# A change to a kernel

A Trainium2 kernel in raw Bass. Each change is traced through the code before it is run; then its result is given, and at the end why.

## The inputs

From the reference program:

~~~python
kernel_name = 'mk_macaron_d1_jaxref_r4_a535d3'
~~~

The reference program's inputs, by name, type and shape:

~~~text
L0_attn_x: float32 [1, 4096, 256]
L0_attn_WQ: float32 [16, 16, 256]
L0_attn_WK: float32 [16, 16, 256]
L0_attn_WV: float32 [16, 16, 256]
L0_attn_WO: float32 [16, 256, 16]
L0_ffn_W_exp: float32 [256, 1024]
L0_ffn_b_exp: float32 [1024]
L0_ffn_up_weights: float32 [10, 512, 2, 2]
L0_ffn_up_bias: float32 [1024]
L0_ffn_down_weights: float32 [10, 512, 2, 2]
L0_ffn_W_con: float32 [1024, 256]
L0_ffn_b_con: float32 [256]
L0_ffn_down_bias: float32 [256]
~~~

## The kernel

This version passes the check below. Parts that the changes do not touch are left out, as marked.

~~~python
import concourse.bass as bass
from concourse import mybir
from contextlib import ExitStack
f32 = mybir.dt.float32
bf16 = mybir.dt.bfloat16
ALU = mybir.AluOpType
ACT = mybir.ActivationFunctionType
AX = mybir.AxisListType
S, D, H, DH = 4096, 256, 16, 16
HID, STAGES = 1024, 10
P = 128
TILE = 512
NT = S // TILE
NB = S // P
BT = TILE // P
DK = D // P
HB = HID // P
INNER = 7
DV = DH + 1
PARTS = 3
GROUPS = 6
SC = GROUPS * DH
SM = SC + PARTS
EPS = 1e-5
CH = [(j, c) for j in range(NT - 1, -1, -1) for c in range(j, -1, -1)]
NCH = len(CH)
LAST = {j: max(n for n, (a, _) in enumerate(CH) if a == j) for j in range(NT)}
NMX = NCH * BT
MX0 = [[(CH.index((j, c)), qs) for c in range(j, -1, -1) for qs in range(BT)] for j in range(NT)]
MX0_START = [sum(len(m) for m in MX0[:j]) for j in range(NT)]
H_AHEAD = 6
MX0_ALL = [i for m in MX0 for i in m]
MX0_FIRST = (BT - 1) * BT
SLICE = 6 * 16
LAG = 2
SB_AT, SA_AT = 2, 28
TB_AT, TA_AT = 4, 30
Q32 = 32
def w_offset(s):
    return 32 * (2 ** s - 1)
MX0_ALONE = MX0_START[NT - 2] + MX0_FIRST
W_LEN = w_offset(INNER)
INNER_DMAS = sum(min(HB, P // 2 ** (s + 1)) for s in range(INNER))
def program(nc, x, w_exp_t, up_w, up_b, down_w, w_con, b_con, down_b, wq, wk, wv, wo, out):
    ctx = ExitStack()
    with ctx:
        def sb(name, shape, dt=f32):
            return ctx.enter_context(nc.sbuf_tensor(name, shape, dt))
        def sem(name):
            return ctx.enter_context(nc.semaphore(name))
        X = sb("X", [P, NB, D])
        OA = sb("OA", [P, NB, D])
        V = sb("V", [P, NB, H, DV])
        QK = sb("QK", [P, 4 * S // 2])
        PG = sb("PG", [P, HB, TILE])
        PB = [[PG[:, 4 * i + 2 * k:4 * i + 2 * k + 2, :] for k in range(2)] for i in range(2)]
        SEL = sb("SEL", [P, Q32])
        VH = sb("VH", [P, NB, DV])
        MU = sb("MU", [P, DK, HID])
        MD = sb("MD", [P, HB, D])
        WQ, WK, WV, WO = (sb(n, [P, DK, D]) for n in ("WQ", "WK", "WV", "WO"))
        XN = sb("XN", [P, BT, D])
        XT = sb("XT", [P, DK, TILE])
        G = PG
        SP3 = [sb(f"SP{i}", [P, PARTS, TILE], bf16) for i in range(2)]
        REST = [sb(f"REST{i}", [P, TILE]) for i in range(2)]
        XN2A, XT2A = (OA[:, 4 * i:4 * i + 4, :] for i in range(2))
        OTS = XT[:, 0, :]
        OS = XN[:, 0, 0:P]
        MASK = sb("MASK", [P, TILE + 3 * P], bf16)
        ident = sb("ident", [P, P])
# ... lines 72 to 74 left out
        DU = sb("DU", [P, 3, 4, 4])
        DD = sb("DD", [P, 3, 4, 4])
        UB = sb("UB", [P, HB])
        GB = sb("GB", [P, HB])
        OB = sb("OB", [P, D])
        OB2 = REST[0][:, 0:D]
        BNS = sb("BNS", [P, NB, 6])
        LN = sb("LN", [P, 4, NB])
        MEAN = sb("MEAN", [P, NB])
        RSTD = sb("RSTD", [P, NB])
        MXP = sb("MXP", [P, NB, NT])
        NEGM = sb("NEGM", [P, 3, NB // 2])
        MP = sb("MP", [P, 2, PARTS, NB // 2], bf16)
        MROW = [sb(f"MROW{i}", [PARTS * NB // 2, P], bf16) for i in range(2)]
        RC = sb("RC", [P, BT])
        PS = ctx.enter_context(nc.psum_tensor("PS", [P, 8 * 512], f32))
        def bank(b, n=512):
            return PS[:, b * 512:b * 512 + n]
        def y_bank(b):
            return bank(6 + b % 2, D)
        TURNS = []
# ... lines 96 to 98 left out
        def turn_bank(kind, i):
            return 2 + TURNS.index((kind, i)) % 3
        def before_in_bank(kind, i):
            n = TURNS.index((kind, i))
            return TURNS[n - 3] if n >= 3 else None
        def qk(i):
            return QK[:, i * (S // 2):(i + 1) * (S // 2)].bitcast(bf16)
# ... lines 106 to 108 left out
        CK, CQ, NK, NQ = (qk(i) for i in range(4))
        oa = OA[:, :, :].rearrange("p a b -> p (a b)")
        vv = V[:, :, :, :].rearrange("p a b c -> p (a b c)")
        g_ = G[:, :, :].rearrange("p a b -> p (a b)")
        def fold_scratch(t):
            o = W_LEN
            return dict(w=t[:, 0:o], a=[t[:, o:o + 1024], t[:, o + 1024:o + 2048]],
                        xa=t[:, o + 2048:o + 2560], xb=t[:, o + 2560:o + 3072], t=t[:, o + 3072:o + 4096])
        FU, FD = fold_scratch(oa), fold_scratch(vv)
        BW = D + 1
        WE = g_[:, 0:HB * BW].rearrange("p (b d) -> p b d", b=HB)
        WC = [t[:, :, :].rearrange("p a b -> p (a b)") for t in (XN, XT)]
        T0 = QK[:, 0:HB * BW].rearrange("p (b d) -> p b d", b=HB)
        T1 = QK[:, HB * BW:2 * HB * BW].rearrange("p (b d) -> p b d", b=HB)
        TT = QK[:, 2 * HB * BW:3 * HB * BW].rearrange("p (b d) -> p b d", b=HB)
        AT = g_[:, 2560:2560 + 1024]
        def wc_block(b):
            return WC[b // 4][:, (b % 4) * D:(b % 4 + 1) * D]
        scratch = {n: nc.dram_tensor(f"{n}_parts", [PARTS, H * DH, S], bf16).ap() for n in "qk"}
        const_rdy, beta_rdy, dve_seq, pool_seq = sem("const_rdy"), sem("beta_rdy"), sem("dve_seq"), sem("pool_seq")
        in_up, in_down, in_we, in_wc, in_d, in_proj, in_bias = (
            sem(n) for n in ("in_up", "in_down", "in_we", "in_wc", "in_d", "in_proj", "in_bias"))
        x_in = [sem(f"x_in{t}") for t in range(NT)]
        a_up, a_down = sem("a_up"), sem("a_down")
        fold_ps, fold_ev, mix_a, mix_v, mu_ps, mu_ev = (
            sem(n) for n in ("fold_ps", "fold_ev", "mix_a", "mix_v", "mu_ps", "mu_ev"))
        at_ps, at_ev, md_ps, md_ev, gb_rdy, ob_rdy = (
            sem(n) for n in ("at_ps", "at_ev", "md_ps", "md_ev", "gb_rdy", "ob_rdy"))
        bns_done, ln_step, var_rdy, std_rdy = sem("bns_done"), sem("ln_step"), sem("var_rdy"), sem("std_rdy")
        xn_rdy, tr_ps, xt_rdy, xb_rdy = sem("xn_rdy"), sem("tr_ps"), sem("xt_rdy"), sem("xb_rdy")
# ... lines 139 to 157 left out
        FREE_Y, FREE_H, FREE_QK, FREE_REST, FREE_V, FREE_MX, FREE_O, FREE_PB = 2, 4, 4, 2, 2, 2, 1, 2
        def seq_f(t):
            return 2 * t - 1 if t else 0
        def seq_p(t):
            return 2 * t + 2 if t < NT - 1 else 2 * NT - 1
        def seq_w(t):
            return 2 * NT + 2 * t
        def seq_f2(t):
            return 2 * NT + 2 * t + 1
        def y_w(t):
            return NT + 2 * t - 1
        def y_f2(t):
            return NT + 2 * t + 2
        Y_W0, Y_LAST = NT, 3 * NT - 1
        def mx0_beside(t):
            late = [(t - 2, i) for i in range(MX0_FIRST, len(MX0[t - 2]))] if t >= 2 else []
            soon = [(t - 1, i) for i in range(min(MX0_FIRST, len(MX0[t - 1])))] if 1 <= t < NT else []
            return late, soon
        x_v = x.rearrange("(t b p) d -> t p b d", p=P, b=BT)
        out_v = out.rearrange("(t b p) d -> t p b d", p=P, b=BT)
        def tile_blocks(t):
            return bass.ds(t * BT, BT) if not isinstance(t, int) else slice(t * BT, (t + 1) * BT)
        def block_at(t, b):
            return bass.ds(t * BT + b, 1) if not isinstance(t, int) else slice(t * BT + b, t * BT + b + 1)
# ... lines 182 to 191 left out
                def over_o(t):
                    return t.rearrange("p (b c) -> p b c", b=HB).unsqueeze(2).to_broadcast([P, HB, 2, n])
# ... lines 194 to 199 left out
        A_FINAL = (INNER - 1) % 2
        def mix_steps(down):
            order = (9, 8, 7) if down else (7, 8, 9)
            wt = DD if down else DU
            for k, s in enumerate(order):
                t = 2 ** (s - INNER)
                for b in range(HB):
                    bit = (b // t) & 1
                    pb = (b // (2 * t)) * t + b % t
                    ia, ib = (bit, 2 + bit) if down else (2 * bit, 2 * bit + 1)
                    yield k, b, b & ~t, b | t, wt[:, s - INNER, pb, ia:ia + 1], wt[:, s - INNER, pb, ib:ib + 1]
        def mix_src(down, k, b):
            if k == 0 and down:
                return wc_block(b)
            w = D if down else BW
            return (T0, T1)[k % 2][:, b, 0:w]
        def mix_dst(down, k, b):
            w = D if down else BW
            return (T1, T0)[k % 2][:, b, 0:w]
        def slot(h, s):
            return (h, s) if s < NCH else (h + 1, s - NCH)
        def tiles_ending(n):
            return [j for j in range(NT) if LAST[j] == n]
        def chain(h, s):
            hh, n = (h, s - 2) if s >= 2 else (h - 1, s - 2 + NCH)
            return [(hh, j) for j in tiles_ending(n)]
        block = ctx.enter_context(nc.Block())
        @block.sync
        def _(sp):
            for i in range(2):
                sp.sem_inc(parts_out[i], 16)
            def inner_weights(src, dst, s, sig):
                n = 2 ** s
                hi = P // (2 * n)
                o = w_offset(s)
                d = dst[:, o:o + HB * n * 4].rearrange("p (b c) -> p b c", b=HB)
                w = src[s].rearrange("(b h c) e -> h b (c e)", b=HB, h=hi)
                if hi <= HB:
                    for k in range(hi):
                        sp.dma_start(d[2 * n * k:2 * n * (k + 1)], w[k:k + 1].to_broadcast([2 * n, HB, n * 4])
                                     ).then_inc(sig, 16)
                else:
                    for b in range(HB):
                        sp.dma_start(d[:, b, :], w[:, b, :].unsqueeze(1).to_broadcast([hi, 2 * n, n * 4])
                                     ).then_inc(sig, 16)
            for s in range(INNER):
                inner_weights(up_w, FU["w"], s, in_up)
            sp.dma_start(WE[:, :, :], w_exp_t.rearrange("(b p) d -> p b d", p=P)).then_inc(in_we, 16)
            for w, d in ((up_w, DU), (down_w, DD)):
                sp.dma_start(d[:, :, :, :], w[INNER:STAGES].rearrange("s (g p) e -> p s g e", p=P)).then_inc(in_d, 16)
            sp.dma_start(UB[:, :], up_b).then_inc(in_d, 16)
            sp.dma_start(OB[:, :], b_con.rearrange("(o d) -> o d", o=1).to_broadcast([P, D])).then_inc(in_bias, 16)
            sp.dma_start(OB2[:, :], down_b.rearrange("(o d) -> o d", o=1).to_broadcast([P, D])).then_inc(in_bias, 16)
            for t in range(NT):
                sp.dma_start(X[:, t * BT:(t + 1) * BT, :], x_v[t]).then_inc(x_in[t], 16)
            for s in range(INNER):
                inner_weights(down_w, FD["w"], s, in_down)
            for i in range(2):
                sp.dma_start(WC[i].rearrange("p (b d) -> p b d", d=D),
                             w_con[i * 512:(i + 1) * 512, :].rearrange("(b p) d -> p b d", p=P)).then_inc(in_wc, 16)
            for d, w in ((WQ, wq), (WK, wk), (WV, wv), (WO, wo)):
                sp.dma_start(d[:, :, :], w.rearrange("(k p) n -> p k n", p=P)).then_inc(in_proj, 16)
            def load_slice(kt, qt, h, j, sig):
                ts = slice(j * TILE, (j + 1) * TILE)
                hs = bass.ds(h * DH, DH) if not isinstance(h, int) else slice(h * DH, (h + 1) * DH)
                def part(name, p0, n, rep):
                    s = scratch[name][p0:p0 + n, hs, ts]
                    return s.to_broadcast([rep, DH, TILE]) if rep > 1 else s
                for dst, name, r0, p0, n, rep in (
                        (kt, "k", 0, 0, 3, 1), (kt, "k", 3, 0, 2, 1), (kt, "k", 5, 0, 1, 1),
                        (qt, "q", 0, 0, 1, 3), (qt, "q", 3, 1, 1, 2), (qt, "q", 5, 2, 1, 1)):
                    g = max(n, rep)
                    if dst is not None:
                        sp.dma_start(dst[r0 * DH:(r0 + g) * DH, ts], part(name, p0, n, rep)).then_inc(sig, 16)
# ... lines 274 to 285 left out
            def load_m(i, g):
                sp.wait_ge(mt_ev, i + 1)
                half = NB // 2
                c0 = (1 - g) * (S // 2)
                for p in range(PARTS):
                    sp.dma_start(CQ[SC + p:SC + p + 1, c0:c0 + S // 2], MROW[g][p * half:(p + 1) * half, :]
                                 ).then_inc(m_ld[g], 16)
# ... lines 293 to 326 left out
        def _(pool):
            seq = [0]
            def link(ins):
                seq[0] += 1
                ins.then_inc(pool_seq, 1)
                pool.wait_ge(pool_seq, seq[0])
            link(nc.gpsimd.memset(ident[:, :], 0.0))
            nc.gpsimd.affine_select(out=ident[:, :], in_=ident[:, :], compare_op=ALU.not_equal, fill=1.0, base=0,
                                    pattern=[[-1, P]], channel_multiplier=1).then_inc(const_rdy, 1)
            link(nc.gpsimd.memset(MASK[:, :], 0.0))
# ... lines 337 to 340 left out
            link(nc.gpsimd.tensor_tensor(SEL[:, :], SEL[:, :], ident[:, 2 * Q32:3 * Q32], ALU.add))
            nc.gpsimd.tensor_tensor(SEL[:, :], SEL[:, :], ident[:, 3 * Q32:4 * Q32], ALU.add).then_inc(const_rdy, 1)
            link(nc.gpsimd.memset(FD["a"][1][:, 0:HB], 1.0))
            pool.wait_ge(beta_rdy, 1)
# ... lines 345 to 347 left out
            def add_bias(t, n):
                pool.wait_ge(xn_rdy, n + 1)
                nc.gpsimd.tensor_tensor(X[:, tile_blocks(t), :], X[:, tile_blocks(t), :],
                                        OB[:, :].unsqueeze(1).to_broadcast([P, BT, D]), ALU.add).then_inc(xb_rdy, 1)
# ... lines 352 to 357 left out
            def copy_v(h, j, done):
                pool.wait_ge(pv_done, done + FREE_PB)
                pool.sem_inc(passed[0], 1)
                hs = slice(h, h + 1) if isinstance(h, int) else bass.ds(h, 1)
                nc.gpsimd.tensor_copy(VH[:, j * BT:(j + 1) * BT, :],
                                      V[:, j * BT:(j + 1) * BT, hs, :].rearrange("p b o v -> p b (o v)")
                                      ).then_inc(vh_rdy, 1)
# ... lines 365 to 391 left out
        def _(act):
# ... lines 393 to 399 left out
            def mix_a_side(down):
                for k, b, ia, ib, wa, wb in mix_steps(down):
                    if b == 0 and (k or down):
                        act.wait_ge(mix_v, HB * (k + 3 * down))
                    nc.scalar.activation(TT[:, b, 0:D if down else BW], mix_src(down, k, ia), ACT.Copy,
                                         scale=wa).then_inc(mix_a, 1)
            mix_a_side(0)
            for i in range(4):
                act.wait_ge(mu_ps, i + 1)
                nc.scalar.activation(MU[:, i // 2, (i % 2) * 512:(i % 2 + 1) * 512], bank(i), ACT.Copy
                                     ).then_inc(mu_ev, 1)
            act.wait_ge(in_wc, 32)
            mix_a_side(1)
            for i in range(2):
                act.wait_ge(at_ps, i + 1)
                nc.scalar.activation(AT[:, i * 512:(i + 1) * 512], bank(4 + i), ACT.Copy).then_inc(at_ev, 1)
            for i in range(4):
                act.wait_ge(md_ps, i + 1)
                nc.scalar.activation(MD[:, 2 * i:2 * i + 2, :].rearrange("p a b -> p (a b)"), bank(4 + i), ACT.Copy,
                                     scale=0.5).then_inc(md_ev, 1)
            def std(k, cols):
                act.wait_ge(var_rdy, k + 1)
                nc.scalar.activation(LN[:, 3, cols], LN[:, 2, cols], ACT.Sqrt).then_inc(std_rdy, 1)
            def gelus(n, y, blocks=range(HB)):
                act.wait_ge(y_ps, y * BT + 1)
                for b in blocks:
                    act.wait_ge(h_ps, n * HB + b + 1)
                    src = bank(turn_bank("h", n * HB + b) if isinstance(n, int) and n < NT else 2 + b % 4)
                    nc.scalar.activation(G[:, b, :], src, ACT.Gelu, bias=GB[:, b:b + 1]
                                         ).then_inc(gelu_done, 1)
            std(0, slice(0, NB))
            act.wait_ge(gb_rdy, 1)
            act.wait_ge(md_ev, 4)
            def high_parts(t):
                for w in range(4):
                    act.wait_ge(parts_out[w % 2], (t * 2 + w // 2) * 16 + 16)
                    act.wait_ge(qk_ps, t * 4 + w + 1)
                    nc.scalar.activation(SP3[w % 2][:, 0, :], bank(turn_bank("qk", t * 4 + w)), ACT.Copy).then_inc(hi_done, 1)
            def take_v(t):
                for b in range(BT):
                    act.wait_ge(v_ps, t * BT + b + 1)
                    nc.scalar.activation(V[:, t * BT + b, :, 0:DH],
                                         y_bank(b).rearrange("p (h v) -> p h v", v=DH), ACT.Copy
                                         ).then_inc(v_ev, 1)
            for t in range(NT + 1):
                if t:
                    std(t, slice(0, BT))
                if t < NT:
                    gelus(t, t, range(H_AHEAD))
                if t:
                    high_parts(t - 1)
                if t < NT:
                    gelus(t, t, range(H_AHEAD, HB))
# ... lines 453 to 456 left out
            def exps(h, n):
                j, c = CH[n]
                act.wait_ge(pv_done, h * NCH + n + 1)
                for half in range(2):
                    q0 = 2 * P if (j == c and half and j) else 0
                    act.wait_ge(st_ps[half], h * NCH + n + 1)
                    nc.scalar.activation(
                        PB[n % 2][half][:, :, q0:TILE],
                        PS[:, half * 1024:half * 1024 + 1024].rearrange("p (k q) -> p k q", k=2)[:, :, q0:TILE],
                        ACT.Exp, scale=1.0 / DH ** 0.5).then_inc(exp_done[half], 1)
            def take_sums(h, j):
                act.wait_ge(pv_done, h * NCH + LAST[j] + 1 + FREE_PB)
                act.wait_ge(os_ps, h * NT + (NT - 1 - j) + 1)
                nc.scalar.activation(OTS[:, :], bank(6), ACT.Copy).then_inc(ot_ev, 1)
            exps(0, 0)
            exps(0, 1)
            def turn(h, more):
                for s in range(LAG, NCH + LAG):
                    if s < NCH or more:
                        exps(*slot(h, s))
                    for j in tiles_ending(s - 1):
                        take_sums(h, j)
# ... lines 479 to 481 left out
            def o_rows(t):
                if not isinstance(t, int):
                    act.wait_ge(tr_ps, seq_w(t - 1) + 1)
                nc.scalar.activation(XN2B[:, :, :], OA[:, tile_blocks(t), :], ACT.Copy).then_inc(or_rdy, 1)
            act.wait_ge(o_ev, H * NT + FREE_O)
            o_rows(0)
            std(NT + 1, slice(0, BT))
            with act.Fori(0, NT - 1) as t:
                o_rows(t + 1)
                gelus(t + NT, y_f2(t) - 1)
                std(t + NT + 2, slice(0, BT))
            gelus(2 * NT - 1, Y_LAST)
        @block.vector
        def _(dve):
            seq = [0]
            def link(ins):
                seq[0] += 1
                ins.then_inc(dve_seq, 1)
                dve.wait_ge(dve_seq, seq[0])
# ... lines 501 to 513 left out
            link(last)
            nc.vector.tensor_scalar(nbeta[:, :], beta[:, :], -1.0, 1.0, ALU.mult, ALU.add).then_inc(beta_rdy, 1)
            dve.wait_ge(beta_rdy, 1)
            dve.wait_ge(in_up, 16 * INNER_DMAS)
            inner_product(nc.vector, FU, link)
            dve.sem_inc(a_up, 1)
            def stats(t, b):
                nc.vector.bn_stats(BNS[:, block_at(t, b), :].rearrange("p o s -> p (o s)"),
                                   X[:, block_at(t, b), :].rearrange("p o d -> p (o d)")).then_inc(bns_done, 1)
            for t in range(NT):
                dve.wait_ge(x_in[t], 16)
                for b in range(BT):
                    stats(t, b)
            def finish_stats(k, cols, w, done, before_std=()):
                def step(ins, n):
                    ins.then_inc(ln_step, 1)
                    dve.wait_ge(ln_step, 5 * k + n)
                L = [LN[:, i, 0:w] for i in range(4)]
                me, mo = BNS[:, cols, 1], BNS[:, cols, 4]
                ve, vo = BNS[:, cols, 2], BNS[:, cols, 5]
                dve.wait_ge(bns_done, done)
                nc.vector.tensor_tensor(L[0], me, mo, ALU.add)
                step(nc.vector.tensor_tensor(L[1], me, mo, ALU.subtract), 1)
                nc.vector.tensor_scalar(MEAN[:, cols], L[0], 0.5, None, ALU.mult)
                step(nc.vector.tensor_tensor(L[2], L[1], L[1], ALU.mult), 2)
                step(nc.vector.tensor_tensor(L[0], ve, vo, ALU.add), 3)
                step(nc.vector.tensor_scalar(L[1], L[0], 1.0 / D, EPS, ALU.mult, ALU.add), 4)
                nc.vector.scalar_tensor_tensor(L[2], L[2], 0.25, L[1], ALU.mult, ALU.add).then_inc(var_rdy, 1)
                for item in before_std:
                    maximum0(*item)
                dve.wait_ge(std_rdy, k + 1)
                step(nc.vector.reciprocal(RSTD[:, cols], L[3]), 5)
            def mix_v_side(down):
                for i, (k, b, ia, ib, wa, wb) in enumerate(mix_steps(down)):
                    if b == 0 and (k or down):
                        dve.wait_ge(mix_v, HB * (k + 3 * down))
                    dve.wait_ge(mix_a, HB * 3 * down + i + 1)
                    nc.vector.scalar_tensor_tensor(mix_dst(down, k, b), mix_src(down, k, ib), wb,
                                                   TT[:, b, 0:D if down else BW], ALU.mult, ALU.add
                                                   ).then_inc(mix_v, 1)
            dve.wait_ge(in_d, 48)
            dve.wait_ge(fold_ev, HB)
            mix_v_side(0)
            dve.wait_ge(mix_v, 3 * HB)
            nc.vector.tensor_tensor(GB[:, :], T1[:, :, D], UB[:, :], ALU.add).then_inc(gb_rdy, 1)
            dve.wait_ge(in_bias, 32)
            link(nc.vector.tensor_tensor(OB[:, :], OB[:, :], OB2[:, :], ALU.add))
            nc.vector.tensor_scalar(OB[:, :], OB[:, :], 0.5, None, ALU.mult).then_inc(ob_rdy, 1)
            dve.wait_ge(mu_ps, 4)
            dve.wait_ge(gb_rdy, 1)
            mix_v_side(1)
            finish_stats(0, slice(0, NB), NB, NB)
            def normalize(dst, t, before):
                if before is not None:
                    dve.wait_ge(tr_ps, before)
                for b in range(BT):
                    last = nc.vector.tensor_scalar(
                        dst[:, b, :], X[:, block_at(t, b), :].rearrange("p o d -> p (o d)"),
                        MEAN[:, block_at(t, b)], RSTD[:, block_at(t, b)], ALU.subtract, ALU.mult)
                last.then_inc(xn_rdy, 1)
            def take_transposed(dst, seq):
                dve.wait_ge(tr_ps, seq + 1)
                for k in range(DK):
                    last = nc.vector.tensor_copy(dst[:, k, :], bank(k))
                last.then_inc(xt_rdy, 1)
            def residual_block(t, y, b, beside=()):
                for item in beside:
                    maximum0(*item)
                dve.wait_ge(y_ps, y * BT + b + 2)
                xb = X[:, block_at(t, b), :].rearrange("p o d -> p (o d)")
                nc.vector.tensor_tensor(xb, y_bank(b), xb, ALU.add).then_inc(y_ev, 1)
            def residual_stats(t, y):
                for b in range(BT):
                    dve.wait_ge(y_ev, y * BT + b + 1 + FREE_Y)
                    stats(t, b)
            def rests(t):
                for w in range(4):
                    u = t * 4 + w
                    dve.wait_ge(hi_done, u + 1)
                    dve.wait_ge(parts_done, u + 1)
                    nc.vector.tensor_tensor(REST[w % 2][:, :], bank(turn_bank("qk", u)), SP3[w % 2][:, 0, :],
                                            ALU.subtract).then_inc(rest_done, 1)
                    dve.wait_ge(rest_done, u + 1 + FREE_QK)
                    nc.vector.tensor_copy(SP3[w % 2][:, 1, :], REST[w % 2][:, :]).then_inc(mid_done, 1)
                    dve.wait_ge(mid_done, u + 1)
                    nc.vector.tensor_tensor(SP3[w % 2][:, 2, :], REST[w % 2][:, :], SP3[w % 2][:, 1, :],
                                            ALU.subtract).then_inc(parts_done, 1)
            def maximum0(j, i):
                n, qs = MX0[j][i]
                maximum(MX0_START[j] + i, n, qs, 5)
            def maximum(seq, n, qs, b):
# ... lines 605 to 607 left out
                if j == c:
# ... lines 609 to 611 left out
                    nc.vector.tensor_tensor_reduce(out=s, in0=s, in1=MASK[:, 3 * P - qs * P:3 * P - qs * P + w],
                                                   scale=1.0, scalar=-3e38, op0=ALU.add, op1=ALU.max,
                                                   accum_out=dst).then_inc(mx_red, 1)
                else:
                    nc.vector.tensor_reduce(dst, bank(b), AX.X, ALU.max).then_inc(mx_red, 1)
            dve.wait_ge(at_ps, 2)
            nc.vector.memset(V[:, :, :, DH:DV], 1.0)
            normalize(XN, 0, None)
            take_transposed(XT, seq_f(0))
            for t in range(NT + 1):
                late, soon = mx0_beside(t)
                if t:
                    finish_stats(t, slice((t - 1) * BT, t * BT), BT, NB + t * BT, late[0:4] if t < NT else ())
                    normalize(XN2A, t - 1, seq_p(t - 2) + 1 if t > 1 else None)
                if t < NT:
                    for item in late[4:8]:
# ... lines 628 to 636 left out
                    normalize(XN, t + 1, seq_f(t) + 1)
                if t + 1 < NT:
                    take_transposed(XT, seq_f(t + 1))
                if t < NT:
                    dve.wait_ge(xb_rdy, t + 1)
                    for b in range(BT):
                        residual_block(t, t, b, soon[BT * (b - 1):BT * b] if b else ())
# ... lines 644 to 647 left out
            dve.wait_ge(v_ev, NT * BT + FREE_V)
            nc.vector.memset(bank(6), 0.0).then_inc(att_init, 1)
            def split_step(g, grp, k):
                i = 2 * g + grp
# ... lines 652 to 667 left out
            def take_rows(i, grp):
                dve.wait_ge(mt_ps, i + 1)
                nc.vector.tensor_copy(MROW[grp][:, :], PS[0:PARTS * NB // 2, 7 * 512 + 256:7 * 512 + 256 + P // 2].bitcast(bf16)
                                      ).then_inc(mt_ev, 1)
            def take_added(h, j):
                q = h * NT + (NT - 1 - j)
                dve.wait_ge(os_ps, q + 2)
                nc.vector.tensor_copy(OS[:, :], bank(7, P)).then_inc(os_ev, 1)
            def take_o(h, j):
                q = h * NT + (NT - 1 - j)
                O = PS[:, 7 * 512 + P:7 * 512 + 2 * P].rearrange("p (b v) -> p b v", v=Q32)
                dve.wait_ge(ot_ps, q + 1)
                dve.wait_ge(o_ev, q + FREE_O)
                nc.vector.reciprocal(RC[:, :], O[:, :, DH]).then_inc(o_rc, 1)
                dve.wait_ge(o_rc, q + 1)
                hs = slice(h * DH, (h + 1) * DH) if isinstance(h, int) else bass.ds(h * DH, DH)
                nc.vector.tensor_tensor(OA[:, j * BT:(j + 1) * BT, hs], O[:, :, 0:DH],
                                        RC[:, :].unsqueeze(2).to_broadcast([P, BT, DH]), ALU.mult).then_inc(o_ev, 1)
# ... lines 686 to 688 left out
            def head_maximum(g, n, qs):
                maximum(g * NMX + n * BT + qs, n, qs, 4 + qs % 2)
# ... lines 691 to 713 left out
            def projected(t, y):
                for b in range(BT):
                    residual_block(t, y, b)
                residual_stats(t, y)
                finish_stats(t + NT + 1, tile_blocks(t), BT, 2 * NB + t * BT + BT)
            take_transposed(XT2B, seq_w(0))
            projected(0, Y_W0)
            normalize(XN, 0, None)
# ... lines 722 to 735 left out
        def _(pe):
# ... lines 737 to 742 left out
            AU, AD = FU["a"][A_FINAL], FD["a"][A_FINAL]
            for b in range(HB):
                mm(bank(b, BW), AU[:, b * P:(b + 1) * P], WE[:, b, :], start=True, stop=True).then_inc(fold_ps, 1)
            pe.wait_ge(fold_ev, HB)
            pe.wait_ge(mix_v, 3 * HB)
            for i in range(4):
                for k in range(4):
                    last = nc.tensor.transpose(PS[:, i * 512 + k * P:i * 512 + (k + 1) * P],
                                               T1[:, (i % 2) * 4 + k, (i // 2) * P:(i // 2 + 1) * P], ident[:, :])
                last.then_inc(mu_ps, 1)
            pe.wait_ge(a_down, 1)
            for i in range(2):
                for k in range(4):
                    b = 4 * i + k
                    last = nc.tensor.transpose(PS[:, (4 + i) * 512 + k * P:(4 + i) * 512 + (k + 1) * P],
                                               AD[:, b * P:(b + 1) * P], ident[:, :])
                last.then_inc(at_ps, 1)
            pe.wait_ge(at_ev, 2)
            pe.wait_ge(mix_v, 6 * HB)
            for i in range(4):
                for k in range(2):
                    b = 2 * i + k
                    last = mm(PS[:, (4 + i) * 512 + k * D:(4 + i) * 512 + (k + 1) * D], AT[:, b * P:(b + 1) * P],
                              T1[:, b, 0:D], start=True, stop=True)
                last.then_inc(md_ps, 1)
            def transposes(src, src_rdy, n, seq):
                pe.wait_ge(src_rdy, n + 1)
                if not (isinstance(seq, int) and seq == 0):
                    pe.wait_ge(xt_rdy, seq)
                for k in range(DK):
                    for b in range(BT):
                        last = nc.tensor.transpose(PS[:, k * 512 + b * P:k * 512 + (b + 1) * P],
                                                   src[:, b, k * P:(k + 1) * P], ident[:, :])
                last.then_inc(tr_ps, 1)
            def turn_free(kind, i):
                before = before_in_bank(kind, i)
                if before and before[0] == "h":
                    pe.wait_ge(gelu_done, before[1] + 1 + FREE_H)
                elif before:
                    pe.wait_ge(rest_done, before[1] + 1 + FREE_QK)
            def up_block(b, dst, beside=()):
                for k in range(DK):
                    last = mm(dst, MU[:, k, b * P:(b + 1) * P], XT[:, k, :],
                              start=(k == 0), stop=(k == DK - 1))
                    if k < DK - 1:
                        for item in beside:
                            maximum0(*item)
                last.then_inc(h_ps, 1)
            def y_block(b, lhs, rhs, nk, beside=()):
                for k in range(nk):
                    last = mm(y_bank(b), lhs[:, k, b * P:(b + 1) * P], rhs[:, k, :],
                              start=(k == 0), stop=(k == nk - 1))
                    if k % 2:
                        for item in beside[k // 2:k // 2 + 1]:
                            maximum0(*item)
                last.then_inc(y_ps, 1)
            def maximum0(j, i):
                seq = MX0_START[j] + i
                if i == 0:
                    pe.wait_ge(ld_nxt[j], SLICE)
                pe.wait_ge(mx_red, seq + FREE_MX)
                maximum(seq, *MX0[j][i], 5)
            def maximum(seq, n, qs, b):
                j, c = CH[n]
                w = (qs + 1) * P if j == c else TILE
                mm(bank(b, w), NQ[0:SC, (BT * j + qs) * P:(BT * j + qs + 1) * P],
                   NK[0:SC, c * TILE:c * TILE + w], start=True, stop=True).then_inc(mx_ps, 1)
            pe.wait_ge(mu_ev, 4)
            pe.wait_ge(md_ev, 4)
            pe.wait_ge(in_proj, 64)
            transposes(XN, xn_rdy, seq_f(0), seq_f(0))
            for t in range(NT + 1):
                late, soon = mx0_beside(t)
                if t < NT:
                    pe.wait_ge(xt_rdy, seq_f(t) + 1)
                    for b in range(H_AHEAD):
                        if t and b == H_AHEAD - 2:
# ... lines 820 to 823 left out
                            maximum0(*item)
                else:
                    transposes(XN2A, xn_rdy, seq_p(t - 1), seq_p(t - 1))
                if t:
                    pe.wait_ge(xt_rdy, seq_p(t - 1) + 1)
                    for w in range(4):
                        u = (t - 1) * 4 + w
                        turn_free("qk", u)
                        for k in range(DK):
                            last = mm(bank(turn_bank("qk", u)), (WQ if w < 2 else WK)[:, k, (w % 2) * P:(w % 2 + 1) * P],
                                      XT2A[:, k, :], start=(k == 0), stop=(k == DK - 1))
                        last.then_inc(qk_ps, 1)
                if t < NT:
                    for b in range(H_AHEAD, HB):
# ... lines 838 to 841 left out
                if t:
                    for b in range(BT):
# ... lines 844 to 847 left out
                        for k in range(DK):
                            last = mm(y_bank(b), XT2A[:, k, b * P:(b + 1) * P], WV[:, k, :],
                                      start=(k == 0), stop=(k == DK - 1))
                        last.then_inc(v_ps, 1)
                if t < NT:
                    pe.wait_ge(gelu_done, t * HB + HB + FREE_H)
                    for b in range(BT):
                        if b < 2 and t:
                            pe.wait_ge(v_ev, (t - 1) * BT + b + 3 + FREE_V)
                        else:
# ... lines 858 to 907 left out
            def add_tiles(h, j, more):
                q = h * NT + (NT - 1 - j)
                if j == NT - 1:
                    pe.wait_ge(mt_ev, 2 * h + 2)
                if j == 3 and more:
                    pe.wait_ge(mt_ev, 2 * h + 3)
                pe.wait_ge(ot_ev, q + 1)
                pe.wait_ge(o_ev, q + FREE_O)
                for b in range(BT):
                    last = mm(PS[b * Q32:(b + 1) * Q32, 7 * 512:7 * 512 + P], SEL[:, :], OTS[:, b * P:(b + 1) * P],
                              start=True, stop=True, skip_group_check=True)
                last.then_inc(os_ps, 1)
            def turn_sums(h, j):
                q = h * NT + (NT - 1 - j)
                pe.wait_ge(os_ev, q + 2)
                nc.tensor.transpose(PS[:, 7 * 512 + P:7 * 512 + 2 * P], OS[:, :], ident[:, :]).then_inc(ot_ps, 1)
            def head_maximum(g, n, qs):
                j, c = CH[n]
                if qs == 0 and j == NT - 1:
                    pe.wait_ge(ld_nxt[c], g * SLICE + SLICE)
                pe.wait_ge(mx_red, g * NMX + n * BT + qs + 1)
                maximum(g * NMX + n * BT + qs, n, qs, 4 + qs % 2)
            def rows(i, grp, evacuated):
                if evacuated is not None:
                    pe.wait_ge(o_ev, evacuated)
                pe.wait_ge(m_rdy, i + 1)
                pe.sem_inc(passed[2], 1)
                nc.tensor.transpose(PS[0:PARTS * NB // 2, 7 * 512 + 256:7 * 512 + 256 + P // 2].bitcast(bf16),
                                    MP[:, grp, :, :].rearrange("p a b -> p (a b)"), identb[:, :]).then_inc(mt_ps, 1)
# ... lines 937 to 975 left out
            def y_blocks(y, blocks, lhs, rhs, nk):
                for b in blocks:
                    pe.wait_ge(y_ev, y * BT + b + 1)
                    y_block(b, lhs, rhs, nk)
            def up2(t, ahead):
                pe.wait_ge(xt_rdy, seq_f2(t) + 1)
                for b in range(HB):
                    if b == 6 and ahead:
                        transposes(XN2B, or_rdy, t + 1, seq_w(t + 1))
                    pe.wait_ge(gelu_done, (t + NT) * HB + b + 1)
                    up_block(b, bank(2 + b % 4))
# ... lines 987 to 1001 left out
def kernel(L0_attn_x, L0_attn_WQ, L0_attn_WK, L0_attn_WV, L0_attn_WO, L0_ffn_W_exp, L0_ffn_b_exp,
# ... lines 1003 to 1006 left out
    def heads_last(w):
        return np.asarray(w).transpose(2, 0, 1).reshape(D, H * DH)
# ... lines 1009 to 1024 left out
    ins = [nc.dram_tensor(n, a.shape, f32, kind="ExternalInput").ap() for n, a in arrays.items()]
    out = nc.dram_tensor("out", (S, D), f32, kind="ExternalOutput").ap()
# ... lines 1027 to 1030 left out
~~~

## The check

Each version is built for the chip and then run in the instruction-level simulator with its race detector on. The run must end, and the outputs must be finite and agree with the reference within bounds. A version can fail by a data race, a semaphore race, a deadlock, NaN or inf, wrong values, a read of memory that it has not written, or a refusal by the build. The simulator fills memory that was never written with NaN and refuses most reads of bytes that still belong to an earlier tile.

## Change 1, to the kernel above

~~~diff
--- before.py
+++ after.py
@@ -40,7 +40,7 @@
     return 32 * (2 ** s - 1)
 MX0_ALONE = MX0_START[NT - 2] + MX0_FIRST
 W_LEN = w_offset(INNER)
-INNER_DMAS = sum(min(HB, P // 2 ** (s + 1)) for s in range(INNER))
+INNER_DMAS = sum(min(2 ** (s + 1), P // 2 ** (s + 1)) for s in range(INNER))
 def program(nc, x, w_exp_t, up_w, up_b, down_w, w_con, b_con, down_b, wq, wk, wv, wo, out):
     ctx = ExitStack()
     with ctx:
@@ -223,40 +223,39 @@
         def chain(h, s):
             hh, n = (h, s - 2) if s >= 2 else (h - 1, s - 2 + NCH)
             return [(hh, j) for j in tiles_ending(n)]
+        def inner_weights(eng, src, dst, s, sig):
+            n = 2 ** s
+            hi = P // (2 * n)
+            o = w_offset(s)
+            d = dst[:, o:o + HB * n * 4].rearrange("p (b c) -> p b c", b=HB)
+            w = src[s].rearrange("(b h c) e -> h b (c e)", b=HB, h=hi)
+            if hi < 2 * n:
+                for k in range(hi):
+                    eng.dma_start(d[2 * n * k:2 * n * (k + 1)], w[k:k + 1].to_broadcast([2 * n, HB, n * 4])
+                                  ).then_inc(sig, 16)
+            else:
+                for r in range(2 * n):
+                    eng.dma_start(d[r:P:2 * n], w).then_inc(sig, 16)
         block = ctx.enter_context(nc.Block())
         @block.sync
         def _(sp):
             for i in range(2):
                 sp.sem_inc(parts_out[i], 16)
-            def inner_weights(src, dst, s, sig):
-                n = 2 ** s
-                hi = P // (2 * n)
-                o = w_offset(s)
-                d = dst[:, o:o + HB * n * 4].rearrange("p (b c) -> p b c", b=HB)
-                w = src[s].rearrange("(b h c) e -> h b (c e)", b=HB, h=hi)
-                if hi <= HB:
-                    for k in range(hi):
-                        sp.dma_start(d[2 * n * k:2 * n * (k + 1)], w[k:k + 1].to_broadcast([2 * n, HB, n * 4])
-                                     ).then_inc(sig, 16)
-                else:
-                    for b in range(HB):
-                        sp.dma_start(d[:, b, :], w[:, b, :].unsqueeze(1).to_broadcast([hi, 2 * n, n * 4])
-                                     ).then_inc(sig, 16)
             for s in range(INNER):
-                inner_weights(up_w, FU["w"], s, in_up)
+                inner_weights(sp, up_w, FU["w"], s, in_up)
             sp.dma_start(WE[:, :, :], w_exp_t.rearrange("(b p) d -> p b d", p=P)).then_inc(in_we, 16)
             for w, d in ((up_w, DU), (down_w, DD)):
                 sp.dma_start(d[:, :, :, :], w[INNER:STAGES].rearrange("s (g p) e -> p s g e", p=P)).then_inc(in_d, 16)
             sp.dma_start(UB[:, :], up_b).then_inc(in_d, 16)
-            sp.dma_start(OB[:, :], b_con.rearrange("(o d) -> o d", o=1).to_broadcast([P, D])).then_inc(in_bias, 16)
-            sp.dma_start(OB2[:, :], down_b.rearrange("(o d) -> o d", o=1).to_broadcast([P, D])).then_inc(in_bias, 16)
             for t in range(NT):
                 sp.dma_start(X[:, t * BT:(t + 1) * BT, :], x_v[t]).then_inc(x_in[t], 16)
-            for s in range(INNER):
-                inner_weights(down_w, FD["w"], s, in_down)
-            for i in range(2):
-                sp.dma_start(WC[i].rearrange("p (b d) -> p b d", d=D),
-                             w_con[i * 512:(i + 1) * 512, :].rearrange("(b p) d -> p b d", p=P)).then_inc(in_wc, 16)
+                if t == 3:
+                    for i in range(2):
+                        sp.dma_start(WC[i].rearrange("p (b d) -> p b d", d=D),
+                                     w_con[i * 512:(i + 1) * 512, :].rearrange("(b p) d -> p b d", p=P)
+                                     ).then_inc(in_wc, 16)
+            for b, d in ((b_con, OB[:, :]), (down_b, OB2)):
+                sp.dma_start(d, b.rearrange("(o d) -> o d", o=1).to_broadcast([P, D])).then_inc(in_bias, 16)
             for d, w in ((WQ, wq), (WK, wk), (WV, wv), (WO, wo)):
                 sp.dma_start(d[:, :, :], w.rearrange("(k p) n -> p k n", p=P)).then_inc(in_proj, 16)
             def load_slice(kt, qt, h, j, sig):
@@ -330,6 +329,8 @@
                 seq[0] += 1
                 ins.then_inc(pool_seq, 1)
                 pool.wait_ge(pool_seq, seq[0])
+            for s in range(INNER):
+                inner_weights(nc.gpsimd, down_w, FD["w"], s, in_down)
             link(nc.gpsimd.memset(ident[:, :], 0.0))
             nc.gpsimd.affine_select(out=ident[:, :], in_=ident[:, :], compare_op=ALU.not_equal, fill=1.0, base=0,
                                     pattern=[[-1, P]], channel_multiplier=1).then_inc(const_rdy, 1)
@@ -408,15 +409,6 @@
                 act.wait_ge(mu_ps, i + 1)
                 nc.scalar.activation(MU[:, i // 2, (i % 2) * 512:(i % 2 + 1) * 512], bank(i), ACT.Copy
                                      ).then_inc(mu_ev, 1)
-            act.wait_ge(in_wc, 32)
-            mix_a_side(1)
-            for i in range(2):
-                act.wait_ge(at_ps, i + 1)
-                nc.scalar.activation(AT[:, i * 512:(i + 1) * 512], bank(4 + i), ACT.Copy).then_inc(at_ev, 1)
-            for i in range(4):
-                act.wait_ge(md_ps, i + 1)
-                nc.scalar.activation(MD[:, 2 * i:2 * i + 2, :].rearrange("p a b -> p (a b)"), bank(4 + i), ACT.Copy,
-                                     scale=0.5).then_inc(md_ev, 1)
             def std(k, cols):
                 act.wait_ge(var_rdy, k + 1)
                 nc.scalar.activation(LN[:, 3, cols], LN[:, 2, cols], ACT.Sqrt).then_inc(std_rdy, 1)
@@ -427,9 +419,18 @@
                     src = bank(turn_bank("h", n * HB + b) if isinstance(n, int) and n < NT else 2 + b % 4)
                     nc.scalar.activation(G[:, b, :], src, ACT.Gelu, bias=GB[:, b:b + 1]
                                          ).then_inc(gelu_done, 1)
-            std(0, slice(0, NB))
+            act.wait_ge(in_wc, 32)
+            mix_a_side(1)
+            std(0, slice(0, NB // 2))
             act.wait_ge(gb_rdy, 1)
-            act.wait_ge(md_ev, 4)
+            def take_md():
+                for i in range(2):
+                    act.wait_ge(at_ps, i + 1)
+                    nc.scalar.activation(AT[:, i * 512:(i + 1) * 512], bank(4 + i), ACT.Copy).then_inc(at_ev, 1)
+                for i in range(4):
+                    act.wait_ge(md_ps, i + 1)
+                    nc.scalar.activation(MD[:, 2 * i:2 * i + 2, :].rearrange("p a b -> p (a b)"), bank(4 + i), ACT.Copy,
+                                         scale=0.5).then_inc(md_ev, 1)
             def high_parts(t):
                 for w in range(4):
                     act.wait_ge(parts_out[w % 2], (t * 2 + w // 2) * 16 + 16)
@@ -443,7 +444,10 @@
                                          ).then_inc(v_ev, 1)
             for t in range(NT + 1):
                 if t:
-                    std(t, slice(0, BT))
+                    std(t + 1, slice(0, BT))
+                if t == 0:
+                    take_md()
+                    std(1, slice(0, NB // 2))
                 if t < NT:
                     gelus(t, t, range(H_AHEAD))
                 if t:
@@ -485,11 +489,11 @@
                 nc.scalar.activation(XN2B[:, :, :], OA[:, tile_blocks(t), :], ACT.Copy).then_inc(or_rdy, 1)
             act.wait_ge(o_ev, H * NT + FREE_O)
             o_rows(0)
-            std(NT + 1, slice(0, BT))
+            std(NT + 2, slice(0, BT))
             with act.Fori(0, NT - 1) as t:
                 o_rows(t + 1)
                 gelus(t + NT, y_f2(t) - 1)
-                std(t + NT + 2, slice(0, BT))
+                std(t + NT + 3, slice(0, BT))
             gelus(2 * NT - 1, Y_LAST)
         @block.vector
         def _(dve):
@@ -520,10 +524,12 @@
             def stats(t, b):
                 nc.vector.bn_stats(BNS[:, block_at(t, b), :].rearrange("p o s -> p (o s)"),
                                    X[:, block_at(t, b), :].rearrange("p o d -> p (o d)")).then_inc(bns_done, 1)
-            for t in range(NT):
+            def first_stats(t):
                 dve.wait_ge(x_in[t], 16)
                 for b in range(BT):
                     stats(t, b)
+            for t in range(NT // 2):
+                first_stats(t)
             def finish_stats(k, cols, w, done, before_std=()):
                 def step(ins, n):
                     ins.then_inc(ln_step, 1)
@@ -556,13 +562,10 @@
             mix_v_side(0)
             dve.wait_ge(mix_v, 3 * HB)
             nc.vector.tensor_tensor(GB[:, :], T1[:, :, D], UB[:, :], ALU.add).then_inc(gb_rdy, 1)
-            dve.wait_ge(in_bias, 32)
-            link(nc.vector.tensor_tensor(OB[:, :], OB[:, :], OB2[:, :], ALU.add))
-            nc.vector.tensor_scalar(OB[:, :], OB[:, :], 0.5, None, ALU.mult).then_inc(ob_rdy, 1)
             dve.wait_ge(mu_ps, 4)
             dve.wait_ge(gb_rdy, 1)
             mix_v_side(1)
-            finish_stats(0, slice(0, NB), NB, NB)
+            finish_stats(0, slice(0, NB // 2), NB // 2, NB // 2)
             def normalize(dst, t, before):
                 if before is not None:
                     dve.wait_ge(tr_ps, before)
@@ -614,14 +617,21 @@
                                                    accum_out=dst).then_inc(mx_red, 1)
                 else:
                     nc.vector.tensor_reduce(dst, bank(b), AX.X, ALU.max).then_inc(mx_red, 1)
+            normalize(XN, 0, None)
+            take_transposed(XT, seq_f(0))
+            dve.wait_ge(in_bias, 32)
+            link(nc.vector.tensor_tensor(OB[:, :], OB[:, :], OB2[:, :], ALU.add))
+            nc.vector.tensor_scalar(OB[:, :], OB[:, :], 0.5, None, ALU.mult).then_inc(ob_rdy, 1)
             dve.wait_ge(at_ps, 2)
             nc.vector.memset(V[:, :, :, DH:DV], 1.0)
-            normalize(XN, 0, None)
-            take_transposed(XT, seq_f(0))
             for t in range(NT + 1):
                 late, soon = mx0_beside(t)
-                if t:
-                    finish_stats(t, slice((t - 1) * BT, t * BT), BT, NB + t * BT, late[0:4] if t < NT else ())
+                if t == 0:
+                    for i in range(NT // 2, NT):
+                        first_stats(i)
+                    finish_stats(1, slice(NB // 2, NB), NB // 2, NB)
+                else:
+                    finish_stats(t + 1, slice((t - 1) * BT, t * BT), BT, NB + t * BT, late[0:4] if t < NT else ())
                     normalize(XN2A, t - 1, seq_p(t - 2) + 1 if t > 1 else None)
                 if t < NT:
                     for item in late[4:8]:
@@ -715,7 +725,7 @@
                 for b in range(BT):
                     residual_block(t, y, b)
                 residual_stats(t, y)
-                finish_stats(t + NT + 1, tile_blocks(t), BT, 2 * NB + t * BT + BT)
+                finish_stats(t + NT + 2, tile_blocks(t), BT, 2 * NB + t * BT + BT)
             take_transposed(XT2B, seq_w(0))
             projected(0, Y_W0)
             normalize(XN, 0, None)
@@ -750,21 +760,6 @@
                     last = nc.tensor.transpose(PS[:, i * 512 + k * P:i * 512 + (k + 1) * P],
                                                T1[:, (i % 2) * 4 + k, (i // 2) * P:(i // 2 + 1) * P], ident[:, :])
                 last.then_inc(mu_ps, 1)
-            pe.wait_ge(a_down, 1)
-            for i in range(2):
-                for k in range(4):
-                    b = 4 * i + k
-                    last = nc.tensor.transpose(PS[:, (4 + i) * 512 + k * P:(4 + i) * 512 + (k + 1) * P],
-                                               AD[:, b * P:(b + 1) * P], ident[:, :])
-                last.then_inc(at_ps, 1)
-            pe.wait_ge(at_ev, 2)
-            pe.wait_ge(mix_v, 6 * HB)
-            for i in range(4):
-                for k in range(2):
-                    b = 2 * i + k
-                    last = mm(PS[:, (4 + i) * 512 + k * D:(4 + i) * 512 + (k + 1) * D], AT[:, b * P:(b + 1) * P],
-                              T1[:, b, 0:D], start=True, stop=True)
-                last.then_inc(md_ps, 1)
             def transposes(src, src_rdy, n, seq):
                 pe.wait_ge(src_rdy, n + 1)
                 if not (isinstance(seq, int) and seq == 0):
@@ -808,9 +803,23 @@
                 mm(bank(b, w), NQ[0:SC, (BT * j + qs) * P:(BT * j + qs + 1) * P],
                    NK[0:SC, c * TILE:c * TILE + w], start=True, stop=True).then_inc(mx_ps, 1)
             pe.wait_ge(mu_ev, 4)
-            pe.wait_ge(md_ev, 4)
+            transposes(XN, xn_rdy, seq_f(0), seq_f(0))
+            pe.wait_ge(a_down, 1)
+            for i in range(2):
+                for k in range(4):
+                    b = 4 * i + k
+                    last = nc.tensor.transpose(PS[:, (4 + i) * 512 + k * P:(4 + i) * 512 + (k + 1) * P],
+                                               AD[:, b * P:(b + 1) * P], ident[:, :])
+                last.then_inc(at_ps, 1)
+            pe.wait_ge(at_ev, 2)
+            pe.wait_ge(mix_v, 6 * HB)
+            for i in range(4):
+                for k in range(2):
+                    b = 2 * i + k
+                    last = mm(PS[:, (4 + i) * 512 + k * D:(4 + i) * 512 + (k + 1) * D], AT[:, b * P:(b + 1) * P],
+                              T1[:, b, 0:D], start=True, stop=True)
+                last.then_inc(md_ps, 1)
             pe.wait_ge(in_proj, 64)
-            transposes(XN, xn_rdy, seq_f(0), seq_f(0))
             for t in range(NT + 1):
                 late, soon = mx0_beside(t)
                 if t < NT:
@@ -851,6 +860,8 @@
                         last.then_inc(v_ps, 1)
                 if t < NT:
                     pe.wait_ge(gelu_done, t * HB + HB + FREE_H)
+                    if t == 0:
+                        pe.wait_ge(md_ev, 4)
                     for b in range(BT):
                         if b < 2 and t:
                             pe.wait_ge(v_ev, (t - 1) * BT + b + 3 + FREE_V)
~~~

### Trace

1. Hunks in order.
- `INNER_DMAS` gets a new formula, used in the `in_up` wait.
- `inner_weights` moves out of the SP block and takes `eng`; its else branch writes `d[r:P:2 * n]`.
- SP: the `WC` loads follow `x_in[3]`, the bias loads follow all X loads, and the down weights leave SP.
- Pool issues the down weights into `FD["w"]` on `in_down`.
- ACT: the `AT`/`MD` copies (banks 4 to 7) become `take_md`, called at t = 0. `act.wait_ge(md_ev, 4)` goes. `std` is split and renumbered.
- DVE: the first stats come in two halves, the `OB` sum moves, `normalize` and `take_transposed` move above `at_ps`, and `finish_stats` is renumbered.
- PE: the first `transposes` moves ahead of the `AD` transposes and the md matmuls. `pe.wait_ge(md_ev, 4)` moves to just before the y blocks of t = 0.

2. Does the DMA count match? For s = 0..6, 2n = 2, 4, 8, 16, 32, 64, 128 and hi = 64, 32, 16, 8, 4, 2, 1. `hi < 2 * n` is false for s = 0..2, giving 2, 4, 8 DMAs, and true for s = 3..6, giving 8, 4, 2, 1. The sum is 29, and the new formula gives 2+4+8+8+4+2+1 = 29. The `in_down` wait is left out.

3. Is the new else branch the same data and legal? At s = 0, `d[r:128:2]` is [64, 8, 4] and `w` is [64, 8, 4]. Partition 2h + r receives `w[h]`, as the old broadcast [hi, 2n, 4n] gave. The partition step sits in dim 0. The Trainium skill's "DMA: Bandwidth & Descriptors" warns of partition steps in later dims; on a stepped dim 0 for a DMA the Trainium skill does not say. A refusal by the build stays possible, not shown. On Pool these are plain copies into columns 0..4063 of `vv`; the `memset(FD["a"][1][:, 0:HB], 1.0)` starts at 4064 + 1024 = 5088, clear of them.

4. Do the stats counts hold? After tiles 0..3, `bns_done` = 16, and `finish_stats(0, ..., NB // 2)` waits 16. `normalize(XN, 0, None)` reads `MEAN`/`RSTD` columns 0..3, written under k = 0 and fenced by `ln_step` >= 5. At t = 0, tiles 4..7 bring 32, matching `done = NB`. `residual_stats` then adds 4 per trip, so `NB + t * BT` is unchanged. k runs 0, 1, then 2..9 for t = 1..8, then `t + NT + 2` = 10..17. ACT runs `std` 0, 1, 2..9, 10, then `t + NT + 3` = 11..17 for t = 0..6. Both sides use width 16 for k = 0 and 1. The two sequences agree in all 18 calls.

5. Is X read for stats before the bias is added? `add_bias(t, n)` waits `xn_rdy >= n + 1`. Tile 0's stats precede its normalize. Tiles 4..7 get stats at t = 0, before their normalize on the same DVE, and `finish_stats(1)` waits `bns_done` 32. `OB2` is read after `in_bias` 32 and before any `rests`. Both reads are covered.

6. Do the moved DVE writes hit `WC`? `XN` and `XT` hold `WC`, read at k = 0 of the down mix. DVE's k = 1 steps wait `mix_v >= 32`, and each step waited `mix_a`. The `normalize` comes after all of that. The PE transposes write banks 0 and 1 after `mu_ev >= 4`, so `MU` has left them.

7. Is there a cycle? ACT: `mix_a_side(1)`, `std(0)`, `take_md` (needs `at_ps`, `md_ps`), `std(1)`. PE needs `xn_rdy` 1, which follows `std_rdy` 1, then `a_down` from Pool, then `at_ev` 2. DVE waits `tr_ps` 1, `in_bias`, `at_ps` 2, then `std_rdy` 2. PE's md matmuls need nothing from DVE past `mix_v` 48. Each wait has a producer that is not behind it.

8. What does the removed `act.wait_ge(md_ev, 4)` leave open? `AT` is `g_[:, 2560:3584]`, blocks 5 and 6 of `G`, which `gelus` overwrites. PE's md matmuls read `AT` and ACT waits `md_ps >= 4` inside `take_md`, which precedes `gelus(0, ...)`. That wait still orders the overwrite.

9. What does the removed `pe.wait_ge(md_ev, 4)` leave open? The md matmul i writes bank 4 + i, so `MD` block pair 0 is in bank 4. ACT reads it at `nc.scalar.activation(MD[...], bank(4 + i), ...)` with i = 0 after `md_ps >= 1`, and raises `md_ev`. In the old code PE waited `md_ev >= 4` before any up block. Now, after the fourth md group, PE meets `in_proj >= 64` and `xt_rdy >= 1`. DVE raises `xt_rdy` before it even waits `at_ps`, so it says nothing of the md copies.

10. Which banks do the t = 0 up blocks write? `turn_bank` returns `2 + TURNS.index(...) % 3`, banks 2, 3, 4. The lines building `TURNS` (96 to 98) and the loop body (820 to 823) are left out. ACT's printed order at t = 0 is h 0..5, h 6..7, with no qk turn before t = 1, so turns 0, 1, 2 are h 0, 1, 2 in banks 2, 3, 4. `before_in_bank` returns None for n < 3, so `turn_free` issues no wait for them. Any three first turns cover bank 4 without a wait.

11. Is the third up block ordered after ACT's read of bank 4? Its write follows only matmuls in PE order. `mx0_beside(0)` is empty, so no `mx_red` wait intervenes. The new `pe.wait_ge(md_ev, 4)` stands after `gelu_done` and all eight up blocks of t = 0, too late. The h 3 wait on `gelu_done` also comes later. The Trainium skill's "Trainium Architecture — The Big Picture" says engines synchronize only through semaphores. No semaphore path leads from ACT's read of bank 4 to PE's write. "PSUM — Partial Sum Buffer" adds that two engines on one bank and quadrant at once collide. On the clock, five md and up groups lie between, so the copy may often finish first; the pair is unordered all the same.

12. The other banks. Banks 6 and 7 (`y_bank`) are first written at t = 0 by y blocks, after the new `md_ev` wait, which also guards the read of `MD`. Bank 5 is written by `maximum0` from t = 1 on. Those three banks are covered.

13. Weighing. Counts, numbering and liveness close. The stepped-partition DMA would be met first if the build refused it, but nothing printed shows a refusal. The unordered pair on bank 4, ACT's `MD` copy against PE's up block 2 of tile 0, exists on every schedule and falls early in the run. The forecast is a data race.

Verdict before the run: it fails with a data race (chance of passing: 12 in 100).

### Result

The version failed with a data race.

~~~text
PsumBankConflict: PSUM bank conflict (core 0): PE WRITE(PS) and the earlier Activation READ(PS) both use PSUM bank 4, partitions 0-31, and nothing orders them: the earlier instruction is Activation instruction #64 and engine PE is only synchronized with Activation instructions through #63.
Prior Instruction I-1320 : ACT Activation wait:S[md_ps]>=1 out=[dt.float32@MD_set:[[2048, 128], [1, 512]]] in=[dt.float32@PS_set+2048:[[4096, 128], [1, 512]], 0, 0.5, 0] func=ActivationFunctionType.Copy  update:S[md_ev]++1
Current Instruction I-4711 :  PE Matmult out=[dt.float32@PS_set+2048:[[4096, 128], [1, 512]]] in=[dt.float32@XT_set:[[1024, 128], [1, 512]], dt.float32@MU_set+256:[[2048, 128], [1, 128]]] start_tensor_calc=True stop_tensor_calc=False tile_size=(128, 128) tile_position=(0, 0) 
~~~

## Trying a fix

Step 11 found this fault. I-1320 is ACT's first `MD` copy, which raises `md_ev` to 1. I-4711 is up block 2, with `MU_set+256` and `start_tensor_calc=True`, on `PS_set+2048`, bank 4. PE needs `md_ev` at 1 before the tile loop.

~~~diff
--- before.py
+++ after.py
@@ -821,4 +821,5 @@
                 last.then_inc(md_ps, 1)
             pe.wait_ge(in_proj, 64)
+            pe.wait_ge(md_ev, 1)
             for t in range(NT + 1):
                 late, soon = mx0_beside(t)
~~~

The wait on `md_ev` at 1 covers the only `MD` copy from bank 4; the kept wait for 4 covers banks 5 to 7 and `MD`. No cycle arises: that copy needs `at_ps` and `md_ps`, both raised earlier by PE. Counts stay unchanged, and increments 2 to 4 follow the first on ACT. A hidden second fault in the moved loads or left-out lines is the main risk. Chance of passing: 87 in 100.

The patched version passed the check.

The run confirms that no reported fault was hidden behind the bank 4 pair; the patched version was not run on a chip. The patch cures the fault. It gives up one overlap: up blocks 0 and 1, likely in banks 2 and 3, now also wait for the first `MD` copy. Of the first three blocks, only block 2 needs that wait. A wait under `for b in range(H_AHEAD):` for `t == 0 and b == 2` would order the same pair and leave blocks 0 and 1 free; that form was not run.

## Why change 1 failed

The deciding rule comes from the Trainium skill's "PSUM — Partial Sum Buffer": two engines on one bank and quadrant need a semaphore between them, whatever addresses they touch. Before the change, `pe.wait_ge(md_ev, 4)` stood ahead of the first up block and protected bank 4.

A chip is exposed too. By that page, an overlap raises `PSUM_COLLISION` and mostly gives the reader wrong data. Whether the two overlap in time on a chip is not run.

The trace in hindsight. Steps 9 to 11 decided it, and they hold.

Step 7 is false in one sentence: "need nothing from DVE past `mix_v` 48". The md matmuls stand behind `transposes`, which waits `xn_rdy >= 1`, raised by `normalize` after the mix. No cycle follows from it.

The counts hold: 29 DMAs, 18 `std` calls, five groups between.

Step 10 rested on the left-out `TURNS` lines, and the message bears it out for block 2 in bank 4; step 7 guessed Pool as the source of `a_down`. Step 3's doubt is settled for the build, which accepted `d[r:P:2 * n]`. The patched version keeps that line and passed; its behaviour on a chip is not run.

To carry over. When a wait on a PSUM evacuation semaphore is moved later on the PE, list every bank that evacuation reads and check each PE write now standing before the wait. The first turns of a bank rotation deserve the closest look, since a helper like `turn_free` issues no wait for them.
